# A change to a kernel

A Trainium2 kernel in raw Bass. Each change is traced through the code before it is run; then its result is given, and at the end why.

## The inputs

From the reference program:

~~~python
kernel_name = 'mk_dlrm_tower_d1_rec_r8_135d03'
~~~

The reference program's inputs, by name, type and shape:

~~~text
dense_ctx: float32 [1024, 16]
ids: int32 [1024, 50]
tbl_0: float32 [1000, 300]
tbl_1: float32 [12500, 300]
tbl_2: float32 [1000, 300]
tbl_3: float32 [1000, 300]
tbl_4: float32 [1250, 300]
tbl_5: float32 [12500, 300]
tbl_6: float32 [1250, 300]
tbl_7: float32 [1000, 300]
tbl_8: float32 [1250, 300]
tbl_9: float32 [12500, 300]
tbl_10: float32 [1000, 300]
tbl_11: float32 [12500, 300]
tbl_12: float32 [1250, 300]
tbl_13: float32 [1250, 300]
tbl_14: float32 [1250, 300]
tbl_15: float32 [1250, 300]
tbl_16: float32 [1000, 300]
tbl_17: float32 [1000, 300]
tbl_18: float32 [12500, 300]
tbl_19: float32 [1000, 300]
tbl_20: float32 [1000, 300]
tbl_21: float32 [1000, 300]
tbl_22: float32 [1250, 300]
tbl_23: float32 [1000, 300]
tbl_24: float32 [1000, 300]
tbl_25: float32 [1000, 300]
tbl_26: float32 [1250, 300]
tbl_27: float32 [1000, 300]
tbl_28: float32 [12500, 300]
tbl_29: float32 [1000, 300]
tbl_30: float32 [1000, 300]
tbl_31: float32 [1250, 300]
tbl_32: float32 [1000, 300]
tbl_33: float32 [1000, 300]
tbl_34: float32 [1000, 300]
tbl_35: float32 [1250, 300]
tbl_36: float32 [1250, 300]
tbl_37: float32 [1250, 300]
tbl_38: float32 [1000, 300]
tbl_39: float32 [1250, 300]
tbl_40: float32 [1000, 300]
tbl_41: float32 [1250, 300]
tbl_42: float32 [1250, 300]
tbl_43: float32 [1250, 300]
tbl_44: float32 [1000, 300]
tbl_45: float32 [1000, 300]
tbl_46: float32 [1250, 300]
tbl_47: float32 [1250, 300]
tbl_48: float32 [1250, 300]
tbl_49: float32 [1250, 300]
r_label_embedding: float32 [1024, 200, 300]
W_top1: float32 [216, 512]
b_top1: float32 [512]
W_top2: float32 [512, 256]
b_top2: float32 [256]
W_top3: float32 [256, 1]
L0_rec_w1: float32 [300, 8]
L0_rec_b1: float32 [8]
L0_rec_w2: float32 [8, 1]
L0_rec_w3: float32 [300, 8]
L0_rec_b3: float32 [8]
L0_rec_w4: float32 [8, 1]
L0_rec_w5: float32 [600, 300]
L0_rec_b5: float32 [300]
L0_rec_w6: float32 [300, 300]
L0_rec_b6: float32 [300]
L0_rec_w7: float32 [44850, 300]
L0_rec_b7: float32 [300]
L0_rec_w8: float32 [600, 300]
L0_rec_b8: float32 [300]
L0_rec_v: float32 [300, 4]
~~~

## The kernel

This version passes the check below. Parts that the changes do not touch are left out, as marked.

~~~python
from contextlib import ExitStack
import numpy as np
import concourse.bass as bass
from concourse import mybir
F32 = mybir.dt.float32
I32 = mybir.dt.int32
ALU = mybir.AluOpType
ACT = mybir.ActivationFunctionType
AX_X = mybir.AxisListType.X
P = 128
BATCH, FIELDS, EMB, LABELS, RANK, HIDDEN = 1024, 50, 300, 200, 4, 8
CTX, TOP1, TOP2 = 16, 512, 256
TILES = BATCH // P
PAD = float(-2 ** 32 + 1)
DISTANCES = EMB // 2
FINE = 5
COARSE = DISTANCES // FINE
THIRD = P // 3
LEFT = EMB - 2 * P - THIRD
PARTS = [(0, COARSE), (2, 1), (3, COARSE // 3), (1, COARSE)]
PART_AT = [0, 30, 31, 41]
FOLDED = (FINE + 1) // 2
ODD = COARSE * LEFT
PHASE_ROWS = [P, P, 2 * ODD, 3 * THIRD]
UNITS = sum(n for _, n in PARTS)
CHUNKS = UNITS * FINE
STAGGER = PART_AT[3]
STARTS = [UNITS * (t // 2) + STAGGER * (t % 2) for t in range(TILES)]
ENDS = [at + UNITS for at in STARTS]
TOTAL = ENDS[-1]
RING = 3
W7_RING = 4
PLACES = 3
HH = 448
FG = 5
NFG = FIELDS // FG
HALF = 2 * FG
HALVES = NFG
SLAB = 8
SLABS = LABELS // SLAB
SLOTS = 4
X_SLOTS = FIELDS // SLAB
END_SLOTS = X_SLOTS + SLOTS
OUT8 = 2
Z_RING = 3
DIAGS = 10
JUNK = 3
LAB_FIELDS = SLOTS * SLAB
QC, QCN = 120, 2 * EMB // 120
EC, ECN = 100, EMB // 100
ZW = LABELS + CTX
ZC, ZCN = ZW // 2, 2
M1, M2 = TOP1 // P, TOP2 // P
CONSTS, FOLD_CONSTS = 8, 6
CHAIN = 8
HEAD_ABS = 2 * FG
NA = 30
GROUPS = [range(NA), range(NA, FIELDS)]
BY_DVE = [range(22, NA), range(40, FIELDS)]
BY_PE = [range(22), range(NA, 40)]
# ... lines 61 to 63 left out
def active(u):
    return sorted((t for t in range(TILES) if STARTS[t] <= u < ENDS[t]), key=lambda t: t % 2)
def part_of(u):
    return sum(u % UNITS >= at for at in PART_AT) - 1
def part_count(u):
    return u // UNITS * len(PARTS) + part_of(u)
def phase_of(u):
    return PARTS[part_of(u)][0], u % UNITS - PART_AT[part_of(u)]
def rows_of(u):
    return PHASE_ROWS[phase_of(u)[0]]
def chunks_of(u):
    return FOLDED if phase_of(u)[0] == 2 else FINE
CHUNKS_IN_ROUND = sum(chunks_of(u) for u in range(UNITS))
def chunks_before(u):
    return u // UNITS * CHUNKS_IN_ROUND + sum(chunks_of(v) for v in range(u % UNITS))
def shifts_of(u):
    return FOLDED if phase_of(u)[0] == 2 else FINE
def fills_of(u):
    return (shifts_of(u) + 1) // 2
def begins_part(u):
    return u % UNITS in PART_AT
def fills_up_to(u):
    return sum(fills_of(v) for v in range(u + 1) if begins_part(v))
def slots_of(u):
    slots = [t % 2 for t in active(u)]
    return slots[0], len(slots)
def hh_at(t):
    return t % 2 * 2 + t // 2 % 2
def gathers(t, j=0):
    alone = t % 2 == 0 and j == NFG - 1
    return 16 * FG * (t // 2 + 1 - alone)
def wsums_before(t):
    return sum(DVE0) + (t - 1) * 2 * FIELDS if t else 0
COST = {"dots": 40, "wsums": 45, "slab": 32, "mask": 15, "normalise": 8, "pooled": 9}
CROSS, UNIT, GATHER, LOAD_W7, LOAD_SLAB = (0, 8, 14), (0, 29, 57), 70, 20, 33
FIRST_SLABS = 58
FIRST_CROSS, GATHERED, FIRST_GATHER, PACE = 45, -230, 63, 75
def plan():
    before, items, tail = [], [[] for _ in range(TOTAL)], []
# ... lines 103 to 115 left out
    def slot_free(n):
        if switch is not None and n >= switch:
            if n < switch + X_SLOTS:
                return weighed[TILES - 1, HALVES - 1]
            return slab_end[n - END_SLOTS]
        return slab_end[n - SLOTS] if n >= SLOTS else weighed.get((1, HALVES - 1), 1e9)
    while c < TOTAL or len(slab_end) < len(slabs):
# ... lines 123 to 159 left out
        if item:
            left = sum(COST[kind] for kind, t, _ in dots + rest if t == rest[0][1])
            urgent = held or left > (STARTS[rest[0][1]] - 9 - u) * (UNIT[2] - CROSS[2]) * 0.8
        if item and at <= now and (urgent or nslab >= wanted or slab_at > now):
            pass
        elif slab and slab_at <= now and (nslab < wanted + 4 or c == TOTAL):
            item = slab
        elif not (item and at <= now):
            now = min(when for when in (1e9 if held else due, at, slab_at) if when > now)
            continue
        here.append(item)
# ... lines 171 to 190 left out
        if kind == "wsums":
            weighed[t, h] = now
            if t + 1 < TILES and (t + 1, h) not in landed:
                gather_end = max(gather_end, now) + GATHER
                landed[t + 1, h] = gather_end + 25
        if kind == "pooled" and t == TILES - 1:
            switch = (nslab + 2 * SLOTS - 1) // SLOTS * SLOTS
    loads = [load[1:] for load in sorted(loads, key=lambda load: load[0])]
# ... lines 199 to 208 left out
BEFORE, ITEMS, TAIL, POOL_TICKS, LOADS, SWITCH = plan()
LABELLED = {item[1]: u for u in range(TOTAL) for item in ITEMS[u] if item[::2] == ("slab", SLABS - 1)}
BY_POOL = [(TILES - 1) * SLABS + s for s in range(1, SLABS, 3)]
TAIL = [(kind, t, s) for kind, t, s in TAIL if t * SLABS + s not in BY_POOL]
assert all((kind, t * SLABS + s) != ("slab", n) for n in BY_POOL for u in ITEMS for kind, t, s in u)
FIRST_SLABS_OF_Z = -(-ZC // SLAB)
FIRST_SUMS = sum(n % SLABS < FIRST_SLABS_OF_Z for n in BY_POOL)
FIRST_Z_SUMS = SLAB * FIRST_SUMS
WARM_ROWS, WARM_COLS = 24, 200
ROWS_OF = {"dots": HALF, "slab": SLAB}
ROWS_BEFORE, _rows = {}, JUNK
for _item in [("dots", 0, h) for h in range(HALVES)] + BEFORE + [i for u in ITEMS for i in u] + TAIL:
    ROWS_BEFORE[_item] = _rows
    _rows += ROWS_OF.get(_item[0], 0)
QUEUED_ROWS = _rows
FIRST_Z_ROWS = max(ROWS_BEFORE[item] for item in TAIL
                   if item[1] == TILES - 1 and item[2] < FIRST_SLABS_OF_Z) + SLAB
def slab_slot(n):
    if n < SWITCH:
        return n % SLOTS, n // SLOTS + 1
    turn, slot = divmod(n - SWITCH + SLOTS, END_SLOTS)
    return slot, turn + (SWITCH // SLOTS if slot < SLOTS else 1)
def schedule():
    at = {}
    for u in range(1, TOTAL):
        if begins_part(u):
            first = u - (9 if phase_of(u)[0] == 2 else 5)
            for n in range(fills_of(u)):
                at[(first + n) * FINE + 2] = ("fill", u, n)
    for t in range(TILES):
        if t:
            at[(STARTS[t] - 7) * FINE + 2] = ("qt", t, 0)
            at[(STARTS[t] - 6) * FINE + 2] = ("h", t, 0)
        if ENDS[t] < TOTAL:
# ... lines 243 to 247 left out
    for t in range(TILES):
        tick = (LABELLED.get(t, TOTAL) + 1) * FINE + 2
        taken = sorted(at)
        while any(tick - 4 < k < tick + 19 for k in taken):
# ... lines 252 to 255 left out
        for n, name in enumerate(tops):
            at[tick + 4 * n] = (name, t, 0)
    end = [("f7t", TILES - 1, 0), ("out8", TILES - 1, 0)] + [(name, t, 0) for t in late for name in (last_tops if t == TILES - 1 else tops)]
    copies = {}
    for tick, (name, of, n) in sorted(at.items()):
        if name == "f7t":
            copies.setdefault(tick - 2, []).append(("f7s", of, 0))
        if name == "fill" and phase_of(of)[0] >= 2:
            copies.setdefault(tick - 2, []).append(("dup", of, n))
        copies.setdefault(tick + (2 if name == "fill" else 3), []).append((name, of, n))
    return at, end, copies
BURSTS, END_BURSTS, COPIES = schedule()
def dlrm_tower(nc, ids, tables, labels, ctx_in, w_score, b_rep, w5, w6, b7_in, w7, w8a_in, w8b,
               v_i, v_j, top1, bias1, top2, bias2, top3, ident_in, y_out):
    with ExitStack() as ctx:
        def sb(name, shape, dt=F32):
            return ctx.enter_context(nc.sbuf_tensor(name, shape, dt))
        def ps(name, shape):
            return ctx.enter_context(nc.psum_tensor(name, shape, F32))
        def sem(name):
            return ctx.enter_context(nc.semaphore(name))
        ident = sb("ident", [P, P])
        w5_sb = sb("w5_sb", [QC + 1, QCN, EMB])
        w68 = sb("w68", [EC + 1, ECN, EMB])
        w8_sb = sb("w8_sb", [EC + 1, ECN, EMB])
        top1_sb = sb("top1_sb", [ZC, ZCN, TOP1])
        bias1_sb = sb("bias1_sb", [P, M1])
# ... lines 283 to 306 left out
        small = sb("small", [P, EMB])
        qt = big[:, 0:QCN * P]
        f7t, ht = (big[:, n * ECN * P:(n + 1) * ECN * P] for n in range(2))
        ones = big[96:P, (QCN - 1) * P:2 * ECN * P]
# ... lines 311 to 319 left out
        def early(rows, *dims):
            n = int(np.prod(dims))
            at[0] += n
            view = lab_flat[0:rows, LAB_FIELDS * EMB - at[0]:LAB_FIELDS * EMB - at[0] + n]
            return view.rearrange("p (a b) -> p a b", a=dims[0]) if len(dims) == 2 else view
        score_w = early(HIDDEN, 2, EMB + 1)
        score_v = early(HIDDEN, 2, P)
        w6t = early(EC, ECN, EMB + 1)
        w8a = early(EC, ECN, EMB)
        b7 = early(EC + 1, ECN, EC + 1)
        junk = sb("junk", [P, JUNK, EMB], mybir.dt.bfloat16)
        waste = sb("waste", [P, 2, EMB], mybir.dt.bfloat16)
        z = sb("z", [P, Z_RING, ZW])
        context = sb("context", [P, TILES, CTX])
        acc = ps("acc", [P, 3, 512])
        coarse = ps("coarse", [P, 2, 512])
        misc = ps("misc", [P, 512])
        heads = ps("heads", [P, 2, 512])
        h1_banks = [acc[:, 0, 0:P], acc[:, 1, 0:P], acc[:, 2, 0:P], coarse[:, 0, 0:P]]
        h2_banks = [misc[:, 0:P], coarse[:, 1, 0:P]]
        score_consts = sem("score_consts")
        fold_consts = sem("fold_consts")
# ... lines 342 to 362 left out
        cross_ready = sem("cross_ready")
# ... lines 364 to 366 left out
        coarse_ready = sem("coarse_ready")
        fine_ready = sem("fine_ready")
        chunk_ready = sem("chunk_ready")
        unit_used = sem("unit_used")
        pe_step = sem("pe_step")
        copied = sem("copied")
        out8_ready = sem("out8_ready")
        slab_loaded = [sem(f"slab_loaded{i}") for i in range(END_SLOTS)]
        y_stored = sem("y_stored")
        multiplied = sem("multiplied")
        sums_done = sem("sums_done")
        copy_ready = sem("copy_ready")
        context_ready = sem("context_ready")
        v_rows = prod[:].rearrange("p r m b -> p (r m b)")[:, 0:2 * CHUNKS * RANK].rearrange(
            "p (two n) -> p two n", two=2)
        label_rows = labels.rearrange("(t p) k e -> t p (k e)", p=P)
        def row_of(t, n):
            return lab[:, n, :] if t == 1 and n < LAB_FIELDS else x[:, n, :]
        def slab_place(slot):
            if slot < SLOTS:
                return lab[:, slot * SLAB:(slot + 1) * SLAB, :]
            return x[:, (slot - SLOTS) * SLAB:(slot - SLOTS + 1) * SLAB, :]
        row8 = heads[:, :, EMB + 1:EMB + 1 + EMB // 2]
        def hh_cols(u, start, *tail):
            tiles = active(u)
            cols = hh[:, bass.ds(hh_at(tiles[0]), 1), bass.ds(start, 1)]
            step = hh_at(tiles[-1]) - hh_at(tiles[0])
            return bass.AP(tensor=cols.tensor, offset=cols.offset,
                           ap=[list(cols.ap[0]), [max(step, 1) * HH, len(tiles)]]
                           + [list(dim) for dim in tail])
        HEAD_BURSTS = [("qt", 0, 0), ("h", 0, 0)] + [("fill", 0, n) for n in range(fills_of(0))]
        steps_in_order = HEAD_BURSTS + [BURSTS[tick] for tick in sorted(BURSTS)] + END_BURSTS
        Z_TURNED = {t: 3 + steps_in_order.index(("zt", t, 0)) for t in range(TILES - 1)}
        Q_TURNED = {t: 3 + steps_in_order.index(("qt", t, 0)) for t in range(TILES)}
        class Steps:
            def __init__(self):
                self.pe = self.copied = self.fine = self.out8 = 0
            def copy(self, name, u, n):
                if name == "fill":
                    self.fine += 1
                elif name == "out8":
                    self.out8 += 1
                elif name == "dup":
                    self.copied += (1 + (phase_of(u)[0] == 2)) * len(range(2 * n, min(2 * n + 2, shifts_of(u))))
                else:
                    self.copied += {"f7s": 1, "qt": 2, "h": 2, "f7t": 2, "zt": 1, "h1": M1, "h2": M2,
                                    "y": 1, "z_first": 1, "h1_first": 0, "z_rest": 1, "h1_rest": M1,
                                    "h2_rest": M2}[name]
        block = ctx.enter_context(nc.Block())
        @block.sync
        def _(sp):
            sp.dma_start(ids_sb[:, 0, :], ids[0:P, :]).then_inc(first_ids, 16)
            sp.dma_start(score_w, w_score).then_inc(score_consts, 16)
            sp.dma_start(score_v, b_rep).then_inc(score_consts, 16)
            sp.dma_start(v_rows[:, 0, :], v_i).then_inc(g_consts, 16)
            sp.dma_start(v_rows[:, 1, :], v_j).then_inc(g_consts, 16)
            sp.dma_start(ident[:], ident_in).then_inc(ident_loaded, 16)
            last = ECN - 1
            for dst, src in ((w6t, w6), (w8a, w8a_in), (w8_sb[0:EC], w8b[0:EC]), (b7[0:EC], b7_in[0:EC]),
                             (w8_sb[EC:EC + 1, last, :], w8b[EC:EC + 1, last, :]),
                             (b7[EC:EC + 1, last, :], b7_in[EC:EC + 1, last, :])):
                sp.dma_start(dst, src).then_inc(fold_consts, 16)
            last = QCN - 1
            for dst, src in ((w5_sb[0:QC], w5[0:QC]), (w5_sb[QC:QC + 1, last, :], w5[QC:QC + 1, last, :]),
                             (top1_sb[:], top1), (top2_sb[:], top2), (bias1_sb[:], bias1),
                             (bias2_sb[:], bias2), (top3_sb[:], top3), (context[:], ctx_in)):
                sp.dma_start(dst, src).then_inc(consts, 16)
            for kind, n in LOADS:
                if kind == "w7":
# ... lines 436 to 445 left out
                elif SWITCH <= n < SWITCH + X_SLOTS:
                    sp.wait_ge(wsum_done, wsums_before(TILES))
                else:
                    held = n - SLOTS if n < SWITCH else n - END_SLOTS
                    if held in BY_POOL:
                        sp.wait_ge(sums_done, SLAB * (BY_POOL.index(held) + 1))
                    else:
                        sp.wait_ge(rows_done, ROWS_BEFORE["slab", held // SLABS, held % SLABS] + SLAB)
                sp.dma_start(slab_place(slot).rearrange("p k e -> p (k e)"),
# ... lines 455 to 457 left out
        def _(pool):
# ... lines 459 to 461 left out
            def gather(t, n):
                pool.indirect_dma_start(
                    out=row_of(t, n), out_offset=None, in_=tables[n],
                    in_offset=bass.IndirectOffsetOnAxis(ap=ids_sb[:, t, n:n + 1], axis=0)
                ).then_inc(landed_alone[n % FG] if t == 0 and n // FG == NFG - 1 else gathered[t % 2][n // FG], 16)
            for n in range(FIELDS):
                gather(0, n)
            pool.wait_ge(ids_loaded, 16)
            pool.wait_ge(copied, ECN + 1)
            for n in range(LAB_FIELDS):
                gather(1, n)
# ... lines 473 to 476 left out
            for t in range(2, TILES):
                for n in range(FIELDS):
                    if t > 2 and n % FG == 0 or t == 2 and n >= LAB_FIELDS and (n == LAB_FIELDS or n % FG == 0):
                        pool.wait_ge(wsum_done, wsums_before(t - 1) + 2 * FG * (n // FG + 1))
                    gather(t, n)
# ... lines 482 to 493 left out
        def _(dve):
# ... lines 495 to 498 left out
            dve.wait_ge(filled, 2)
            dve.wait_ge(copied, 1)
            def make_g():
                dve.wait_ge(g_consts, 32)
                dve.tensor_tensor(v_rows[:, 0, :], v_rows[:, 0, :], v_rows[:, 1, :],
                                  ALU.mult).then_inc(g_ready, 1)
                dve.wait_ge(g_ready, 1)
                dve.tensor_reduce(g_all[:], v_rows[:, 0, :].rearrange("p (n r) -> p n r", r=RANK),
                                  AX_X, ALU.add).then_inc(g_ready, 1)
            def row(count, in0, in1, out, parts=1):
                dve.wait_ge(rows_done, count - JUNK + 1)
                unused = junk[:, count % JUNK, :]
                if parts > 1:
                    unused, in0 = (v.rearrange("p (h e) -> p h e", h=parts) for v in (unused, in0))
                dve.scalar_tensor_tensor(unused, in0, 1.0, in1, ALU.mult, ALU.mult,
                                         accum_out=out).then_inc(rows_done, 1)
            def dots(t, half):
                alone = t == 0 and half == NFG - 1
                if not alone:
                    dve.wait_ge(gathered[t % 2][half], gathers(t, half))
                for i in range(HALF):
                    n, head = (half * HALF + i) // 2, i % 2
                    if alone and head == 0:
                        dve.wait_ge(landed_alone[n % FG], 16)
                    row(ROWS_BEFORE["dots", t, half] + i, row_of(t, n), heads[:, head, 0:EMB],
                        score[:, t % 2, head, n:n + 1])
            def then(t, k):
                dve.wait_ge(chain, CHAIN0 + (t - 1) * CHAIN + k)
            def mask(t):
                dve.wait_ge(abs_done, FIELDS * (t + 1))
                dve.tensor_scalar(empty[:], absum[:, t % 2, :], 0.0, None, ALU.is_equal).then_inc(chain, 1)
                dve.wait_ge(exp1_done, 2 * (t + 2))
                then(t, 1)
                dve.memset(rsum, 0.0).then_inc(chain, 1)
                for head in range(2):
                    dve.copy_predicated(score[:, t % 2, head, :], empty[:], pads[:]).then_inc(chain, 1)
                then(t, 4)
                dve.tensor_reduce(top, score[:, t % 2], AX_X, ALU.max).then_inc(chain, 1)
                then(t, 5)
                dve.tensor_scalar(ntop, top, -1.0, None, ALU.mult).then_inc(ntop_ready, 1)
            def normalise(t):
                dve.wait_ge(exp2_done, 2 * (t + 2))
                dve.reciprocal(rsum, exsum).then_inc(chain, 1)
                then(t, 6)
                for head in range(2):
                    dve.tensor_scalar(ex[:, head, :], ex[:, head, :], rsum[:, head:head + 1], None,
                                      ALU.mult).then_inc(chain, 1)
                then(t, 8)
            def weigh(t, k, n, head, part):
                if k < 4:
                    dve.tensor_scalar(part, row_of(t, n), ex[:, head, n:n + 1], None,
                                      ALU.mult).then_inc(wsum_done, 1)
                else:
                    dve.wait_ge(wsum_done, wsums_before(t) + k - 3)
                    dve.scalar_tensor_tensor(part, row_of(t, n), ex[:, head, n:n + 1], part,
                                             ALU.mult, ALU.add).then_inc(wsum_done, 1)
            def wsums(t, half):
                for k in range(half * HALF, (half + 1) * HALF):
                    weigh(t, k, k // 2, k % 2, qa[:, k // 2 % 2, k % 2, :])
            def pooled(t):
                dve.wait_ge(wsum_done, wsums_before(t + 1))
                dve.wait_ge(pe_step, Q_TURNED[t - 1])
                dve.tensor_tensor(q[:].rearrange("p (h e) -> p h e", h=2), qa[:, 0], qa[:, 1],
                                  ALU.add).then_inc(q_ready, 1)
                dve.wait_ge(q_ready, t + 1)
# ... lines 564 to 577 left out
            def first_group():
                dve.memset(columns[:, 2:4, :], 0.0).then_inc(chain, 1)
                first_top(0, top_a, 1)
                dve.tensor_scalar(ntop, top_a, -1.0, None, ALU.mult).then_inc(ntop_ready, 1)
            def weigh_first(i):
                n, head = BY_DVE[0][i // 2], i % 2
                if i == 0:
                    dve.wait_ge(exp2_done, 2)
                part = qa[:, i // 2 % 2, head, :]
                if i < 4:
                    dve.tensor_scalar(part, x[:, n, :], ex[:, head, n:n + 1], None,
                                      ALU.mult).then_inc(wsum_done, 1)
                else:
                    dve.wait_ge(wsum_done, i - 3)
                    dve.scalar_tensor_tensor(part, x[:, n, :], ex[:, head, n:n + 1], part,
                                             ALU.mult, ALU.add).then_inc(wsum_done, 1)
            def second_group():
# ... lines 595 to 616 left out
                for i in range(DVE0[1]):
                    n, head = BY_DVE[1][i // 2], i % 2
                    part = sums[i // 2 % 2][:, head, :]
                    if i < 4:
                        dve.tensor_scalar(part, x[:, n, :], ex[:, head, n:n + 1], None,
                                          ALU.mult).then_inc(wsum_done, 1)
                    else:
                        dve.wait_ge(wsum_done, DVE0[0] + i - 3)
                        dve.scalar_tensor_tensor(part, x[:, n, :], ex[:, head, n:n + 1], part,
                                                 ALU.mult, ALU.add).then_inc(wsum_done, 1)
                dve.wait_ge(diag_used, PE0[0])
                dve.tensor_tensor(qa[:, 0], qa[:, 0], acc[:, 1:3, 0:EMB], ALU.add).then_inc(first_sums, 1)
                dve.wait_ge(first_sums, 2)
                dve.wait_ge(wsum_done, sum(DVE0))
# ... lines 631 to 636 left out
                dve.wait_ge(diag_used, sum(PE0))
                dve.tensor_tensor(sums[1], qa[:, 0], coarse[:, :, 0:EMB], ALU.add).then_inc(q_ready, 1)
                dve.wait_ge(q_ready, 1)
            def cross(u):
                if begins_part(u):
                    dve.wait_ge(fine_ready, fills_up_to(u))
                dve.wait_ge(coarse_ready, u + 1)
                if u >= RING:
                    dve.wait_ge(unit_used, u - RING + 1)
                rows, chunks = rows_of(u), chunks_of(u)
                slot, n = slots_of(u)
                window = coarse[0:rows, u % 2, slot * P:(slot + n) * P]
                window = bass.AP(tensor=window.tensor, offset=window.offset,
                                 ap=[list(window.ap[0]), [0, chunks], [1, n * P]])
# ... lines 651 to 653 left out
            def add_context(t):
                if t >= Z_RING:
                    dve.wait_ge(pe_step, Z_TURNED[t - Z_RING])
                    dve.wait_ge(y_stored, 16 * (t - Z_RING + 1))
                dve.tensor_copy(z[:, t % Z_RING, LABELS:ZW], context[:, t, :]).then_inc(context_ready, 1)
# ... lines 659 to 701 left out
            take(BEFORE)
            for u in range(TOTAL):
                cross(u)
                take(ITEMS[u])
            take(TAIL)
        @block.tensor
        def _(pe):
            steps = Steps()
            def done(ins):
                ins.then_inc(pe_step, 1)
                steps.pe += 1
            def after_copies():
                pe.wait_ge(copied, steps.copied)
                if steps.fine:
                    pe.wait_ge(fine_ready, steps.fine)
                if steps.out8:
                    pe.wait_ge(out8_ready, steps.out8)
            def turn_coarse(u):
                pe.wait_ge(picked_ready, u + 1)
                if phase_of(u)[0] == 2:
                    pe.wait_ge(half_picked, u // UNITS + 1)
                if u >= 2:
                    pe.wait_ge(cross_ready, u - 1)
                rows = rows_of(u)
                for t in active(u):
                    last = pe.transpose(coarse[0:rows, u % 2, t % 2 * P:(t % 2 + 1) * P],
                                        picked[:, u % RING, t % 2, 0:rows], ident[:])
                last.then_inc(coarse_ready, 1)
            def turn_fine(u, n):
                phase, _ = phase_of(u)
                rows = PHASE_ROWS[phase]
                for m in range(2 * n, min(2 * n + 2, shifts_of(u))):
                    for t in active(u):
                        dst = misc[0:rows, (m % 2 * 2 + t % 2) * P:(m % 2 * 2 + t % 2 + 1) * P]
                        if phase < 2:
                            start = (EMB, P)[phase] - m
                            last = pe.transpose(dst, hh[:, hh_at(t), start:start + P], ident[:])
                        else:
                            last = pe.transpose(dst, dup[:, m % 2, t % 2, 0:rows], ident[:])
                done(last)
            def scratch(t):
                return acc[:, t % 3, :]
            def turn_q(t):
                pe.wait_ge(q_ready, t + 1)
                for c in range(QCN):
                    dst = scratch(t)[0:QC, c * P:(c + 1) * P] if c < 4 else misc[0:QC, 0:P]
                    last = pe.transpose(dst, q[:, c * QC:(c + 1) * QC], ident[:])
                done(last)
            def make_h(t):
                dst = scratch(t)[:, 0:EMB]
                for c in range(QCN):
                    rows = QC + (c == QCN - 1)
                    last = pe.matmul(dst, qt[0:rows, c * P:(c + 1) * P], w5_sb[0:rows, c, :],
                                     start=c == 0, stop=c == QCN - 1)
                done(last)
            def turn_f7(t):
                for c in range(ECN):
                    pe.transpose(scratch(t)[0:EC, c * P:(c + 1) * P], f7s[:, c * EC:(c + 1) * EC], ident[:])
                for c in range(ECN):
                    last = pe.transpose(misc[0:EC, c * P:(c + 1) * P],
                                        hh[:, hh_at(t), c * EC:(c + 1) * EC], ident[:])
                done(last)
            def make_out8(t):
                dst = scratch(t)[:, 0:EMB]
                for c in range(ECN):
                    pe.matmul(dst, f7t[0:EC, c * P:(c + 1) * P], w8_sb[0:EC, c, :], start=c == 0, stop=False)
                for c in range(ECN):
                    rows = EC + (c == ECN - 1)
                    last = pe.matmul(dst, ht[0:rows, c * P:(c + 1) * P], w68[0:rows, c, :],
                                     start=False, stop=c == ECN - 1)
                done(last)
            def turn_z(t):
                pe.wait_ge(rows_done, ROWS_BEFORE["slab", t, SLABS - 1] + SLAB)
                pe.wait_ge(context_ready, t + 1)
                for c in range(ZCN):
                    last = pe.transpose(misc[0:ZC, c * P:(c + 1) * P], z[:, t % Z_RING, c * ZC:(c + 1) * ZC], ident[:])
                done(last)
            def make_h1(bank):
                for m in range(M1):
                    for c in range(ZCN):
                        last = pe.matmul(acc[:, bank, m * P:(m + 1) * P], top1_sb[:, c, m * P:(m + 1) * P],
                                         zt[:, c * P:(c + 1) * P], start=c == 0, stop=c == ZCN - 1)
                done(last)
            def make_h2():
                for m in range(M2):
                    for c in range(M1):
                        last = pe.matmul(misc[:, m * P:(m + 1) * P], top2_sb[:, c, m * P:(m + 1) * P],
                                         h1t[:, c * P:(c + 1) * P], start=c == 0, stop=c == M1 - 1)
                done(last)
            def turn_part(c, done_rows, sums):
                t = TILES - 1
                pe.wait_ge(rows_done, done_rows)
                pe.wait_ge(sums_done, sums)
                pe.wait_ge(context_ready, TILES)
                done(pe.transpose(misc[0:ZC, c * P:(c + 1) * P], z[:, t % Z_RING, c * ZC:(c + 1) * ZC], ident[:]))
            def h1_part(c):
                for m in range(M1):
                    last = pe.matmul(h1_banks[m], top1_sb[:, c, m * P:(m + 1) * P], zt[:, c * P:(c + 1) * P],
                                     start=c == 0, stop=c == ZCN - 1)
                    if c:
                        done(last)
            def make_h2_rest():
                for c in range(M1):
                    pe.wait_ge(copied, steps.copied - M1 + c + 1)
                    for m in range(M2):
                        last = pe.matmul(h2_banks[m], top2_sb[:, c, m * P:(m + 1) * P],
                                         h1t[:, c * P:(c + 1) * P], start=c == 0, stop=c == M1 - 1)
                done(last)
            def keep_warm():
                rows = QUEUED_ROWS
                for n in range(rows - WARM_ROWS, rows):
                    pe.wait_ge(rows_done, n)
                    pe.matmul(coarse[:, 1, 0:WARM_COLS], ident[0:EC, :], w68[0:EC, 0, 0:WARM_COLS],
                              start=True, stop=True)
            def make_y():
                for c in range(M2):
                    last = pe.matmul(misc[0:1, 0:P], top3_sb[:, c:c + 1], h2t[:, c * P:(c + 1) * P],
                                     start=c == 0, stop=c == M2 - 1)
                done(last)
            def burst(name, of, n, bank):
                if name == "f7t":
                    steps.copy("f7s", of, n)
                if name == "h2_rest":
                    make_h2_rest()
                    steps.copy(name, of, n)
                    return
                if name == "fill" and phase_of(of)[0] >= 2:
                    steps.copy("dup", of, n)
                after_copies()
                if name == "fill":
                    turn_fine(of, n)
                elif name == "qt":
                    turn_q(of)
                elif name == "h":
                    make_h(of)
                elif name == "f7t":
                    turn_f7(of)
                elif name == "out8":
                    make_out8(of)
                elif name == "zt":
                    turn_z(of)
                elif name == "h1":
                    make_h1(bank)
                elif name == "h2":
                    make_h2()
                elif name == "y":
                    make_y()
                elif name == "z_first":
                    turn_part(0, FIRST_Z_ROWS, FIRST_Z_SUMS)
                elif name == "h1_first":
                    h1_part(0)
                    keep_warm()
                elif name == "z_rest":
                    turn_part(1, QUEUED_ROWS, SLAB * len(BY_POOL))
                elif name == "h1_rest":
                    h1_part(1)
                steps.copy(name, of, n)
            pe.wait_ge(score_consts, 32)
            for head in range(2):
                last = pe.matmul(heads[:, head, 0:EMB + 1], score_v[:, head, :], score_w[:, head, :],
                                 start=True, stop=True)
            done(last)
            pe.wait_ge(fold_consts, 16 * FOLD_CONSTS)
            pe.wait_ge(filled, 2)
            for m in range(ECN):
                cols = EC + (m == ECN - 1)
                for c in range(ECN):
                    last = pe.matmul(acc[0:cols, m, 0:EMB], w6t[:, c, m * EC:m * EC + cols], w8a[:, c, :],
                                     start=c == 0, stop=m < ECN - 1 and c == ECN - 1)
            for c in range(ECN):
                rows = EC + (c == ECN - 1)
                last = pe.matmul(acc[0:EC + 1, ECN - 1, 0:EMB], b7[0:rows, c, :], w8_sb[0:rows, c, :],
                                 start=False, stop=c == ECN - 1)
            done(last)
            steps.copied += ECN + 1
            pe.wait_ge(copied, steps.copied)
            for group, sums in enumerate((acc[:, 1:3], coarse)):
                for i in range(PE0[group]):
                    n, head = BY_PE[group][i // 2], i % 2
                    k = sum(PE0[:group]) + i
                    pe.wait_ge(diag_ready, k + 1)
                    pe.matmul(sums[:, head, 0:EMB], diag[:, k % DIAGS, :], x[:, n, :],
                              start=i < 2, stop=i >= PE0[group] - 2).then_inc(diag_used, 1)
            pe.wait_ge(ident_loaded, 16)
            pe.wait_ge(consts, 16 * CONSTS)
            def unread(times, bank):
                for _ in range(times):
                    pe.matmul(bank, ident[0:EC, :], w68[0:EC, 0, 0:EMB], start=True, stop=True)
            unread(1, misc[:, 0:EMB])
            for name, of, n in HEAD_BURSTS:
                burst(name, of, n, 0)
                unread({"qt": 2, "h": 2}.get(name, 0), acc[:, 1, 0:EMB])
            for u in range(2):
                turn_coarse(u)
            unread(2, acc[:, 1, 0:EMB])
            for u in range(TOTAL):
                rows, chunks, tiles = rows_of(u), chunks_of(u), active(u)
                pe.wait_ge(w7_loaded[u % W7_RING], 16 * (u // W7_RING + 1))
                for m in range(FINE):
                    if m < chunks:
                        pe.wait_ge(chunk_ready, chunks_before(u) + m + 1)
                        for t in tiles:
                            last = pe.matmul(acc[:, t % 3, 0:EMB],
                                             prod[0:rows, u % RING, m, t % 2 * P:(t % 2 + 1) * P],
                                             w7_sb[0:rows, u % W7_RING, m * EMB:(m + 1) * EMB],
                                             start=u == STARTS[t] and m == 0,
                                             stop=u == ENDS[t] - 1 and m == chunks - 1)
                        if m == chunks - 1:
                            last.then_inc(unit_used, 1)
                    if m == 0 and u + 2 < TOTAL:
                        turn_coarse(u + 2)
                    if u * FINE + m in BURSTS:
                        name, of, n = BURSTS[u * FINE + m]
                        burst(name, of, n, (max(t for t in range(TILES) if STARTS[t] <= u) + 1) % 3)
            for name, of, n in END_BURSTS:
                burst(name, of, n, TILES % 3)
        @block.scalar
        def _(act):
            steps = Steps()
            def turned():
                steps.pe += 1
                act.wait_ge(pe_step, steps.pe)
            def copy(out, in_, func=ACT.Copy, **kw):
                act.activation(out, in_, func, **kw).then_inc(copied, 1)
            def pick_window(u):
                phase, k = phase_of(u)
                slot, n = slots_of(u)
                out = picked[:, u % RING, slot:slot + n, :]
                if phase < 2:
                    cols = hh_cols(u, P * phase + FINE * k + 1, [1, P])
                elif phase == 2:
                    cols = hh_cols(u, 2 * P + THIRD + 1, [FINE, COARSE], [1, LEFT])
                    half = out[:, :, ODD:2 * ODD].rearrange("p t (k n) -> p t k n", k=COARSE)
                    out = out[:, :, 0:ODD].rearrange("p t (k n) -> p t k n", k=COARSE)
                else:
                    cols = hh_cols(u, 2 * P + 3 * FINE * k + 1, [FINE, 3], [1, THIRD])
                    out = out[:, :, 0:3 * THIRD].rearrange("p t (k n) -> p t k n", k=3)
                if u >= RING:
                    act.wait_ge(coarse_ready, u - RING + 1)
                act.activation(out, cols, ACT.Copy).then_inc(picked_ready, 1)
                if phase == 2:
                    act.activation(half, cols, ACT.Copy).then_inc(half_picked, 1)
            def repeat_fine(u, n):
                phase, _ = phase_of(u)
                slot, tiles = slots_of(u)
                start, width = ((2 * P + THIRD, LEFT), (2 * P, THIRD))[phase - 2]
                times = (COARSE, 3)[phase - 2]
                for m in range(2 * n, min(2 * n + 2, shifts_of(u))):
                    cols = hh_cols(u, start - m, [0, times], [1, width])
                    copy(dup[:, m % 2, slot:slot + tiles, 0:times * width].rearrange(
                        "p t (k n) -> p t k n", k=times), cols)
                    if phase == 2:
                        copy(dup[:, m % 2, slot:slot + tiles, ODD:2 * ODD].rearrange(
                            "p t (k n) -> p t k n", k=times), hh_cols(u, start - FOLDED - m, [0, times], [1, width]))
            def copy_fine(u, n):
                rows = rows_of(u)
                slot, tiles = slots_of(u)
                ms = range(2 * n, min(2 * n + 2, shifts_of(u)))
                made = misc[0:rows, 0:len(ms) * 2 * P].rearrange("p (m b) -> p m b", b=2 * P)
                act.activation(fine[0:rows, part_count(u) % PLACES, ms[0]:ms[-1] + 1,
                                    slot * P:(slot + tiles) * P],
                               made[:, :, slot * P:(slot + tiles) * P], ACT.Copy).then_inc(fine_ready, 1)
            def respond(name, of, n, bank):
                made = steps.copied
                if name == "h1_first":
                    return
                if name == "f7s":
                    act.wait_ge(unit_used, ENDS[of])
                    copy(f7s, acc[:, of % 3, 0:EMB])
                elif name == "dup":
                    repeat_fine(of, n)
                else:
                    turned()
                if name == "fill":
                    copy_fine(of, n)
                elif name == "qt":
                    copy(qt[0:QC, 0:4 * P], acc[0:QC, of % 3, :])
                    copy(qt[0:QC, 4 * P:5 * P], misc[0:QC, 0:P])
                elif name == "h":
                    copy(hh[:, hh_at(of), 0:EMB], acc[:, of % 3, 0:EMB])
                    copy(hh[:, hh_at(of), EMB:HH], acc[:, of % 3, 0:HH - EMB])
                    act.wait_ge(copied, made + 2)
                elif name == "f7t":
                    copy(f7t[0:EC, :], acc[0:EC, of % 3, 0:ECN * P])
                    copy(ht[0:EC, :], misc[0:EC, 0:ECN * P])
                elif name == "out8":
                    if of >= OUT8:
                        act.wait_ge(rows_done, ROWS_BEFORE["slab", of - OUT8, SLABS - 1] + SLAB)
                    act.activation(out8[:, of % OUT8, :], acc[:, of % 3, 0:EMB],
                                   ACT.Copy).then_inc(out8_ready, 1)
                elif name == "zt":
                    copy(zt, misc[0:ZC, 0:ZCN * P])
                elif name == "h1":
                    for m in range(M1):
                        copy(h1t[:, m * P:(m + 1) * P], acc[:, bank, m * P:(m + 1) * P], ACT.Relu,
                             bias=bias1_sb[:, m:m + 1])
                elif name == "z_first":
                    copy(zt[:, 0:P], misc[0:ZC, 0:P])
                elif name == "z_rest":
                    copy(zt[:, P:2 * P], misc[0:ZC, P:2 * P])
                elif name == "h1_rest":
                    for m in range(M1):
# ... lines 1004 to 1009 left out
                elif name == "h2":
                    for m in range(M2):
                        copy(h2t[:, m * P:(m + 1) * P], misc[:, m * P:(m + 1) * P], ACT.Relu,
                             bias=bias2_sb[:, m:m + 1])
                elif name == "y":
                    if of:
                        act.wait_ge(y_stored, 16 * of)
                    copy(z[0:1, of % Z_RING, 0:P], misc[0:1, 0:P])
                    act.wait_ge(copied, made + 1)
                    act.dma_start(y_out[of * P:(of + 1) * P, :].rearrange("b o -> o b"),
                                  z[0:1, of % Z_RING, 0:P]).then_inc(y_stored, 16)
                steps.copy(name, of, n)
            def sum_abs(t, n):
                if t == 0 and n // FG == NFG - 1:
                    act.wait_ge(landed_alone[n % FG], 16)
                else:
                    act.wait_ge(gathered[t % 2][n // FG], gathers(t, n // FG))
                if FIELDS * t + n >= 2:
                    act.wait_ge(abs_done, FIELDS * t + n - 1)
                act.activation(waste[:, n % 2, :], row_of(t, n), ACT.Abs,
                               accum_out=absum[:, t % 2, n:n + 1]).then_inc(abs_done, 1)
            def sum_rows(n):
                act.wait_ge(multiplied, n + 1)
                slot, _ = slab_slot(BY_POOL[n])
                for k in range(SLAB):
                    column = BY_POOL[n] % SLABS * SLAB + k
                    product = slab_place(slot)[:, k, :]
                    act.activation(product, product, ACT.Copy,
                                   accum_out=z[:, (TILES - 1) % Z_RING, column:column + 1]).then_inc(sums_done, 1)
            def exp_scores(t, fields=range(FIELDS)):
                act.wait_ge(rows_done, ROWS_BEFORE["dots", t, fields[-1] // FG] + HALF)
                for head in range(2):
                    scores = score[:, t % 2, head, fields[0]:fields[-1] + 1]
                    act.activation(scores, scores, ACT.Exp,
                                   bias=score_b[:, head:head + 1]).then_inc(exp1_done, 1)
            def exp_softmax(t):
                act.wait_ge(ntop_ready, t + 2)
                for head in range(2):
                    act.activation(ex[:, head, :], score[:, t % 2, head, :], ACT.Exp,
                                   bias=ntop[:, head:head + 1],
                                   accum_out=exsum[:, head:head + 1]).then_inc(exp2_done, 1)
            def exp_first(group):
# ... lines 1052 to 1058 left out
                for head in range(2):
                    act.activation(ex[:, head, lo:hi], score[:, 0, head, lo:hi], ACT.Exp,
                                   bias=ntop[:, head:head + 1],
                                   accum_out=(exsum if group else exsum_a)[:, head:head + 1]
                                   ).then_inc(exp2_done, 1)
            def make_diags(group, some):
                for i in some:
                    n, head = BY_PE[group][i // 2], i % 2
                    k = sum(PE0[:group]) + i
                    if k >= DIAGS:
                        act.wait_ge(diag_used, k - DIAGS + 1)
                    act.activation(diag[:, k % DIAGS, :], ident[:], ACT.Copy,
                                   scale=ex[:, head, n:n + 1]).then_inc(diag_ready, 1)
            turned()
            copy(score_b[:], heads[:, :, EMB])
            act.wait_ge(copied, 1)
            def abs_group(j):
                for n in range(j * FG, (j + 1) * FG):
                    sum_abs(0, n)
# ... lines 1078 to 1080 left out
            for m in range(ECN):
                cols = EC + (m == ECN - 1)
                copy(w68[0:cols, m, :], acc[0:cols, m, 0:EMB])
            steps.copied += ECN + 1
            act.wait_ge(copied, steps.copied)
            for j in range(3, NA // FG):
                abs_group(j)
# ... lines 1088 to 1092 left out
            for i, j in enumerate(late):
                make_diags(0, range(PE0[0] * i // (len(late) + 1), PE0[0] * (i + 1) // (len(late) + 1)))
                abs_group(j)
            exp_scores(0, GROUPS[1])
            made = PE0[0] * len(late) // (len(late) + 1)
            make_diags(0, range(made, made + 4))
            exp_first(1)
            make_diags(0, range(made + 4, PE0[0]))
            act.wait_ge(chain, 16)
            make_diags(1, range(PE0[1]))
            for n in range(HEAD_ABS // 2):
                sum_abs(1, n)
            for name, of, n in HEAD_BURSTS:
                respond(name, of, n, 0)
                if name == "qt":
                    for n in range(HEAD_ABS // 2, HEAD_ABS):
                        sum_abs(1, n)
# ... lines 1110 to 1114 left out
            for u in range(TOTAL):
# ... lines 1116 to 1118 left out
                for m in range(FINE):
                    if m < chunks_of(u):
                        chunk = prod[0:rows, u % RING, m, slot * P:(slot + n) * P]
                        pair = u % UNITS * FINE + m
                        act.activation(chunk, chunk, ACT.Copy,
                                       scale=g_all[0:rows, pair:pair + 1]).then_inc(chunk_ready, 1)
                    if m == 1 and u + RING < TOTAL:
                        pick_window(u + RING)
                    tick = u * FINE + m
                    for name, of, i in COPIES.get(tick, ()):
                        respond(name, of, i, (max(t for t in range(TILES) if STARTS[t] <= u) + 1) % 3)
                    for name, t, i in POOL_TICKS.get(tick, ()):
                        if name == "abs":
                            sum_abs(t, i)
# ... lines 1133 to 1137 left out
            for name, of, n in END_BURSTS:
                for summed in {"zt": range(2), "z_first": range(2, FIRST_SUMS),
                               "z_rest": range(FIRST_SUMS, len(BY_POOL))}.get(name, ()):
                    sum_rows(summed)
                respond(name, of, n, TILES % 3)
# ... lines 1143 to 1156 left out
_OUT = ((BATCH, 1), "float32")
def kernel(**inputs):
# ... lines 1159 to 1166 left out
    def pair_rows(idx):
        out = np.zeros((UNITS, FINE, P, RANK), np.float32)
        out[once] = a["L0_rec_v"][idx[once]]
        return out.transpose(2, 0, 1, 3).reshape(P, -1)
    def split(w, rows):
        return w.reshape(-1, rows, w.shape[-1]).transpose(1, 0, 2)
    def columns(b, rows):
        return b.reshape(-1, rows).T
    def with_row(w, b):
        out = np.zeros((w.shape[0] + 1, *w.shape[1:]), np.float32)
        out[:-1], out[-1, -1] = w, b
        return out
    b7 = np.zeros((EC + 1, ECN, EC + 1), np.float32)
    b7[:EC, :, EC] = columns(a["L0_rec_b7"], EC)
    b7[EC, ECN - 1, EC] = 1.0
    w_score = np.stack([np.concatenate([a["L0_rec_w1"], a["L0_rec_b1"][None]]).T,
                        np.concatenate([a["L0_rec_w3"], a["L0_rec_b3"][None]]).T], 1)
    v_score = np.stack([np.repeat(a["L0_rec_w2"], P, 1), np.repeat(a["L0_rec_w4"], P, 1)], 1)
    arrays = {
# ... lines 1186 to 1189 left out
        "w5": with_row(split(a["L0_rec_w5"], QC), a["L0_rec_b5"]),
        "w6t": split(np.concatenate([a["L0_rec_w6"].T, a["L0_rec_b6"][:, None]], 1), EC), "b7": b7,
        "w7": w7.reshape(UNITS, P, -1),
        "w8a": split(a["L0_rec_w8"][:EMB], EC),
        "w8b": with_row(split(a["L0_rec_w8"][EMB:], EC), a["L0_rec_b8"]),
        "v_i": pair_rows(lo), "v_j": pair_rows(hi),
        "top1": split(a["W_top1"], ZC),
# ... lines 1197 to 1202 left out
    for name, array in arrays.items():
        array = np.ascontiguousarray(array)
        sent[f"in_{name}"] = array
        aps[name] = nc.dram_tensor(f"in_{name}", array.shape, mybir.dt.from_np(array.dtype),
                                   kind="ExternalInput").ap()
    shape, dtype = _OUT
    y = nc.dram_tensor("out_y", shape, mybir.dt.from_np(np.dtype(dtype)), kind="ExternalOutput").ap()
# ... lines 1210 to 1216 left out
~~~

## The check

Each version is built for the chip and then run in the instruction-level simulator with its race detector on. The run must end, and the outputs must be finite and agree with the reference within bounds. A version can fail by a data race, a semaphore race, a deadlock, NaN or inf, wrong values, a read of memory that it has not written, or a refusal by the build. The simulator fills memory that was never written with NaN and refuses most reads of bytes that still belong to an earlier tile. The race detector takes semaphore waits and drains, with what follows from them, as order. Queue order serves between TensorE's matmuls and transposes, except in the row-tile case below; on another engine it does not order a compute instruction's write after an earlier compute instruction's read, whatever the distance. It also counts as data races, when nothing orders them, two engines on one PSUM bank and 32-partition quadrant, reads included; two matmuls from different row tiles of one tiling mode into one bank and quadrant; and two Pool instructions in which different Q7 cores both read or both write the same 16 partitions, the cores being counted from each operand's start partition. A wait on an engine's compute instruction covers its earlier compute instructions. Most reads of SBUF or PSUM bytes last written under another tensor's name are refused, padding included.

## Change 1, to the kernel above

~~~diff
--- before.py
+++ after.py
@@ -398,6 +398,8 @@
         steps_in_order = HEAD_BURSTS + [BURSTS[tick] for tick in sorted(BURSTS)] + END_BURSTS
         Z_TURNED = {t: 3 + steps_in_order.index(("zt", t, 0)) for t in range(TILES - 1)}
         Q_TURNED = {t: 3 + steps_in_order.index(("qt", t, 0)) for t in range(TILES)}
+        def fill_bank(u, n):
+            return (misc[:], acc[:, 1, :], acc[:, 2, :])[n % 3 if u == 0 else 0]
         class Steps:
             def __init__(self):
                 self.pe = self.copied = self.fine = self.out8 = 0
@@ -732,7 +734,7 @@
                 rows = PHASE_ROWS[phase]
                 for m in range(2 * n, min(2 * n + 2, shifts_of(u))):
                     for t in active(u):
-                        dst = misc[0:rows, (m % 2 * 2 + t % 2) * P:(m % 2 * 2 + t % 2 + 1) * P]
+                        dst = fill_bank(u, n)[0:rows, (m % 2 * 2 + t % 2) * P:(m % 2 * 2 + t % 2 + 1) * P]
                         if phase < 2:
                             start = (EMB, P)[phase] - m
                             last = pe.transpose(dst, hh[:, hh_at(t), start:start + P], ident[:])
@@ -827,7 +829,12 @@
                     return
                 if name == "fill" and phase_of(of)[0] >= 2:
                     steps.copy("dup", of, n)
-                after_copies()
+                if name == "fill" and of == 0:
+                    pe.wait_ge(copied, steps.copied)
+                    if n >= 3:
+                        pe.wait_ge(fine_ready, n - 2)
+                else:
+                    after_copies()
                 if name == "fill":
                     turn_fine(of, n)
                 elif name == "qt":
@@ -886,14 +893,15 @@
             pe.wait_ge(consts, 16 * CONSTS)
             def unread(times, bank):
                 for _ in range(times):
-                    pe.matmul(bank, ident[0:EC, :], w68[0:EC, 0, 0:EMB], start=True, stop=True)
-            unread(1, misc[:, 0:EMB])
+                    pe.matmul(bank, ident[0:EC, :], w68[0:EC, 0, 0:2 * P], start=True, stop=True)
+            spare = coarse[:, 1, 2 * P:4 * P]
+            unread(2, misc[:, 0:2 * P])
             for name, of, n in HEAD_BURSTS:
                 burst(name, of, n, 0)
-                unread({"qt": 2, "h": 2}.get(name, 0), acc[:, 1, 0:EMB])
+                unread({"qt": 2, "h": 2}.get(name, 0), spare)
             for u in range(2):
                 turn_coarse(u)
-            unread(2, acc[:, 1, 0:EMB])
+            unread(3, acc[:, 0, 0:2 * P])
             for u in range(TOTAL):
                 rows, chunks, tiles = rows_of(u), chunks_of(u), active(u)
                 pe.wait_ge(w7_loaded[u % W7_RING], 16 * (u // W7_RING + 1))
@@ -957,7 +965,7 @@
                 rows = rows_of(u)
                 slot, tiles = slots_of(u)
                 ms = range(2 * n, min(2 * n + 2, shifts_of(u)))
-                made = misc[0:rows, 0:len(ms) * 2 * P].rearrange("p (m b) -> p m b", b=2 * P)
+                made = fill_bank(u, n)[0:rows, 0:len(ms) * 2 * P].rearrange("p (m b) -> p m b", b=2 * P)
                 act.activation(fine[0:rows, part_count(u) % PLACES, ms[0]:ms[-1] + 1,
                                     slot * P:(slot + tiles) * P],
                                made[:, :, slot * P:(slot + tiles) * P], ACT.Copy).then_inc(fine_ready, 1)
~~~

### Trace

**Step 1. The hunks.**
- Hunk 1 adds `fill_bank(u, n)`: `misc`, `acc[:, 1, :]` or `acc[:, 2, :]` by `n % 3` when `u == 0`, otherwise `misc`.
- Hunk 2 points `dst` in `turn_fine` at `fill_bank(u, n)`, with the same columns.
- Hunk 3 replaces `after_copies()` for fills of unit 0 with a wait on `copied`, plus a wait on `fine_ready` for `n >= 3`.
- Hunk 4 narrows `unread` to 256 columns and retargets it: two into `misc[:, 0:256]`, two each after "qt" and "h" into `spare = coarse[:, 1, 256:512]`, three into `acc[:, 0, 0:256]`.
- Hunk 5 points `made` in `copy_fine` at `fill_bank(u, n)`.

**Step 2. Numbers for unit 0.** `phase_of(0)` is phase 0, `shifts_of(0) = 5`, `fills_of(0) = 3`, so `n` is 0, 1, 2 and the `n >= 3` wait is never emitted. `UNITS = 30 + 1 + 10 + 30 = 71`, `STARTS[1] = 41`, `active(0) = [0]`, `slots_of(0) = (0, 1)`, rows 128. Each 512-column fp32 row is 2 KiB, one bank: `acc` 3, `coarse` 2, `misc` 1, `heads` 2, eight in all, and no allocation changes. The conditional parses as `(n % 3) if u == 0 else 0`, so every later fill keeps `misc` and `after_copies()`.

**Step 3. Do writer and reader agree on bytes?**
- n = 0: m = 0, 1 write `misc` columns 0:128 and 256:384.
- n = 1: m = 2, 3 write the same columns of `acc[:, 1]`.
- n = 2: m = 4 writes columns 0:128 of `acc[:, 2]`.

`made[:, :, 0:128]` with `b = 256` reads 0:128 and 256:384 for two shifts, and 0:128 for one. Each range was just written under the same tensor name. TensorE writing PSUM and ScalarE reading fp32 PSUM are legal, and the shapes are those of before.

**Step 4. Semaphore counts.** `pe_step` is 2 after the two opening `done` calls, 3 after "qt", 4 after "h", then 5, 6, 7 for the fills. ScalarE's `turned()` waits for 5, 6, 7 before the three `copy_fine` calls. All increments are attached to TensorE instructions, and the Trainium skill ("TensorE: Matmul & The Clock Gate") states that matmuls finish in program order, so each value has one meaning even when TensorE runs ahead. `steps.copy(name, of, n)` still runs, so `steps.fine` reaches 3. `unread` increments nothing, and `Q_TURNED` and `Z_TURNED` keep their values.

**Step 5. The removed waits.** The old code waited `fine_ready >= 1` before fill 1 and `>= 2` before fill 2. Those kept a transpose out of `misc` while the previous `copy_fine` read it. Is a bank still shared? Fill 1 writes `acc` bank 1 while ScalarE may read `misc`; fill 2 writes `acc` bank 2 while ScalarE may read `misc` or bank 1. The three banks are distinct, so no pair meets. The wait that remains is `copied >= 4 + 2 + 2 = 8`. It covers the "qt" copy out of `misc[0:QC, 0:P]` and both "h" copies into `hh`. The fills read `hh` columns 296 to 428, inside the 448 written.

**Step 6. Earlier users of `acc` banks 1 and 2.** ScalarE's `copy(w68[0:cols, m, :], acc[0:cols, m, 0:EMB])` is covered by `copied >= 4`. VectorE reads `acc[:, 1:3, 0:EMB]` in the `first_sums` add, and later issues the add with `.then_inc(q_ready, 1)`. `turn_q(0)` runs `pe.wait_ge(q_ready, 1)`, and a wait on an engine's compute instruction covers its earlier compute instructions, so that read ends before fill 1. Lines 595 to 616 and 631 to 636 of `second_group` are left out; they stand before the same increment.

**Step 7. Later writers of the three banks.** Could TensorE reuse bank 1 or 2 before `copy_fine` has read it? Between the fills and the main loop it writes only `coarse` and `acc` bank 0. For u < 41 the loop accumulates into `acc[:, 0]` only. Every ordinary burst passes `after_copies()`, which now waits `fine_ready >= 3` or more. That includes the fill for u = 30 at tick `21 * 5 + 2 = 107` into `misc`, and ("qt", 1) at tick `34 * 5 + 2 = 172` into `scratch(1)`. Tile 1's accumulation at u = 41 and tile 2's scratch follow these in the queue, so all reuse lies behind the wait.

**Step 8. `spare` in `coarse` bank 1.** The diagonal matmuls write `coarse[:, head, 0:300]`, and VectorE reads `coarse[:, :, 0:EMB]`, which overlaps columns 256:300 of `spare`. That read is the very instruction that increments `q_ready`. The first `unread` into `spare` comes after `burst("qt", ...)` with its `q_ready >= 1` wait, so the write follows the read. The opening `unread(2, misc...)`, which precedes that wait, does not touch `coarse`. Meanwhile ScalarE reads `acc` bank 0 and `misc`, different banks. The next VectorE read of bank 1 is `cross(1)`, behind `coarse_ready >= 2`, which `turn_coarse(1)` raises after all four spare matmuls. Its window is columns 0:128, and no printed window passes column 256, so the junk is never consumed. Lines 651 to 653 of `cross` are left out.

**Step 9. `unread(3, acc[:, 0, 0:256])`.** The last readers of bank 0 are the two "h" copies, counts 7 and 8, and TensorE waited for 8 before fill 0. Tile 0's first matmul has `start=u == STARTS[t] and m == 0` true over columns 0:300. The Trainium skill ("PSUM — Partial Sum Buffer") states that such a matmul clears the bank's bits and overwrites, so the junk is replaced. No open accumulation group lives in bank 0, in `misc` or in `coarse` bank 1 at any `unread`.

**Step 10. Operands and row tiles of `unread`.** `ident[0:100, :]` gives K = 100, M = 128; `w68[0:100, 0, 0:256]` gives N = 256, matching each `[128, 256]` target inside one bank. `w68` was written before `copied >= 4`. All neighbouring matmuls and transposes start at partition 0 with 100 to 128 rows, the same row tile, so queue order serves. Before the second `misc` matmul stands only its twin, and no printed line of another engine uses `misc` before the "qt" copy at `pe_step >= 3`.

**Step 11. Transposes onto set bits.** Banks 1 and 2 hold set bits from the diagonal sums. The flag that `pe.transpose` carries is not in the printed lines. The correct result of `turn_q(0)`, landing in `acc` bank 0 columns that accumulating matmuls had written, requires the call to overwrite, and the fills use the identical call with fp32 operands.

**Step 12. Deadlock.** Waits were only removed and no increment moved. `copied >= 8` depends on ScalarE work that needs `pe_step >= 4`, already issued, so no cycle forms.

**Step 13. Forecast.** No fault was found. The riskiest new access is the junk matmul into `coarse[:, 1, 256:512]` against VectorE's read of `coarse[:, :, 0:EMB]`, closed by `pe.wait_ge(q_ready, t + 1)` in `turn_q`. Next is the reuse of `acc` banks 1 and 2, closed by the same wait and by `fine_ready >= 3` in `after_copies`. The version is expected to pass.

Verdict before the run: it passes the check (chance of passing: 90 in 100).

### Result

The version passed the check. It also gave the right result on a Trainium2 chip.

## Why change 1 passed

A near version failed with a data race:

~~~text
PsumBankConflict: PSUM bank conflict (core 0): DVE READ(coarse) and the earlier PE WRITE(coarse) both use PSUM bank 4, partitions 0-31, and nothing orders them: the earlier instruction is PE instruction #104 and engine DVE is only synchronized with PE instructions through #101.
Prior Instruction I-10237 :  PE Matmult out=[dt.float32@coarse_set+768:[[1024, 128], [1, 256]]] in=[dt.float32@w68_set:[[900, 100], [1, 256]], dt.float32@ident_set:[[128, 100], [1, 128]]] start_tensor_calc=True stop_tensor_calc=True tile_size=(128, 128) tile_position=(0, 0) 
[cut]
~~~

From that version to this one:

~~~diff
--- before.py
+++ after.py
@@ -902,5 +902,5 @@
             for u in range(2):
                 turn_coarse(u)
-            unread(3, spare)
+            unread(3, acc[:, 0, 0:2 * P])
             for u in range(TOTAL):
                 rows, chunks, tiles = rows_of(u), chunks_of(u), active(u)
~~~

The easiest place to break was the last group of junk matmuls, issued right after `for u in range(2): turn_coarse(u)`. `turn_coarse(1)` writes `coarse[0:rows, 1, 0:128]` and raises `coarse_ready` to 2, which releases `cross(1)` on VectorE to read that bank.

The near version followed with `unread(3, spare)`, into `coarse[:, 1, 256:512]`, the same bank. Its message shows `coarse_set+768`, which is 512 + 256, and 256 columns, as in `spare`. VectorE is synchronized through #101, and the write is #104, three later, matching three `unread` matmuls. The reader is likely `cross(1)`; its line is cut.

The columns, 0:128 and 256:512, are disjoint, but that does not help. The Trainium skill ("PSUM — Partial Sum Buffer") states that two engines on one bank and quadrant collide even at different addresses, and the message applies the same rule.

The line that holds is `unread(3, acc[:, 0, 0:2 * P])`. The last readers of that bank are the two "h" copies, covered by `pe.wait_ge(copied, steps.copied)` at 8 before the first fill. The next printed reader, the "f7s" copy, waits on `unit_used`. Tile 0's first matmul has `start` true and replaces the junk. The four earlier writes into `spare` precede `turn_coarse(1)`, so `coarse_ready >= 2` covers them.

The trace in hindsight. Steps 8 and 9 decided it: step 8 placed all four `spare` matmuls before `turn_coarse(1)` raises `coarse_ready` to 2, and step 9 cleared the last three in `acc` bank 0. Step 5 is false in "columns 296 to 428": the starts 300 − m for m = 0 to 4 give columns 296 to 427, the slice ending at 428. Step 13 ranked the `q_ready` wait first; the near run points to the `coarse_ready` order of step 8. Steps 6 and 8 rested partly on left-out lines of `second_group` and `cross`, and step 11 inferred the unprinted transpose flag from the passing code. The pass and the correct chip result settle these for this run.

To carry over. When warm-up matmuls are pointed at unused PSUM columns, check by bank and quadrant, not by column, that each one is issued before the TensorE increment which releases another engine's next access to that bank, and that other engines' earlier accesses to that bank are already waited for.
